# A change to a kernel

A Trainium2 kernel in raw Bass. Each change is traced through the code before it is run; then its result is given, and at the end why.

## The inputs

From the reference program:

~~~python
kernel_name = 'mk_decoder_preln_d2_seqx_r4_84fe50'
~~~

The reference program's inputs, by name, type and shape:

~~~text
x: float32 [8, 256, 512]
ctx_512: float32 [8, 256, 128]
L0_attn_Wq: float32 [512, 512]
L0_attn_bq: float32 [512]
L0_attn_Wk: float32 [512, 512]
L0_attn_bk: float32 [512]
L0_attn_Wv: float32 [512, 512]
L0_attn_bv: float32 [512]
L0_attn_Wo: float32 [512, 512]
L0_attn_bo: float32 [512]
L0_ffn_w_gate: float32 [2048, 512]
L0_ffn_w_up: float32 [2048, 512]
L0_ffn_w_down: float32 [512, 2048]
L1_attn_Wx: float32 [512, 288]
L1_attn_Wg: float32 [512, 512]
L1_attn_bg: float32 [512]
L1_attn_Wo: float32 [512, 512]
L1_attn_A: float32 [32, 128]
L1_attn_Dp: float32 [32]
L1_xattn_Wq: float32 [512, 512]
L1_xattn_Wkv_expand: float32 [1024, 128]
L1_xattn_Wout: float32 [512, 512]
L1_ffn_W: float32 [512, 512]
L1_ffn_gate_w: float32 [8, 512]
L1_ffn_A: float32 [8, 16, 512]
L1_ffn_B: float32 [8, 512, 16]
~~~

## The kernel

This version passes the check below. Parts that the changes do not touch are left out, as marked.

~~~python
from contextlib import ExitStack
import concourse.bass as bass
from concourse import mybir
F32 = mybir.dt.float32
BF16 = mybir.dt.bfloat16
F16 = mybir.dt.float16
FP8 = mybir.dt.float8e4
I32 = mybir.dt.int32
ALU = mybir.AluOpType
ACT = mybir.ActivationFunctionType
AX = mybir.AxisListType
P = 128
EPS = 1e-5
MASKED = -1e30
EXPONENT = 0x7F800000
BLOCK = 32
# ... lines 17 to 22 stand in the diff
        "fnngnhghhghhighfihhfggihhfhhgghhhhiiiii"),
    "pe": (
# ... lines 25 to 85 left out
class Own:
    def __init__(self, engine, sem):
        self.engine, self.sem, self.n = engine, sem, 0
    def __call__(self, instruction):
        instruction.then_inc(self.sem, 1)
        self.n += 1
        return self.n
    def wait(self, mark=None):
        self.engine.wait_ge(self.sem, self.n if mark is None else mark)
class Banks:
# ... lines 96 to 104 stand in the diff
    a = ap.unsqueeze(axis)
    return a.broadcast_to([count if i == axis else n for i, n in enumerate(a.shape)])
class Split:
    def __init__(self, high, low):
        self.high, self.low = high, low
    def view(self, f):
        return Split(f(self.high), f(self.low))
def product_terms(stationary, moving):
    return ((stationary.high, moving.high), (stationary.high, moving.low), (stationary.low, moving.high))
def build(nc, x, ctx_rows, ctx_cols, A, F, M, G, Xd, out):
    B, S, D = x.shape
    DC = D // P
    TT = S // P
    L = ctx_cols.shape[1]
    PAIRS = B // 2
    H1, HD1 = 16, 32
    H2, HD2, KV2 = 32, 16, 8
    I = F["gate"].shape[0]
    FB = I // 512
    FC = I // P
    NH, N = M["Wx_delta"].shape[1] // 2, P
    E, R = 8, 16
    ER = E * R
    assert (S, D, L, DC, TT) == (256, 512, 128, 4, 2) and NH == 32
    top = ExitStack()
    with top:
        def sb(stack, name, shape, dt=F32):
            return stack.enter_context(nc.sbuf_tensor(name, shape, dt))
        numbers = []
        def sem(name):
            semaphore = top.enter_context(nc.semaphore(name))
            numbers.append(semaphore.num)
            return semaphore
# ... lines 138 to 146 left out
        bank = [top.enter_context(nc.psum_tensor(f"bank{i}", [P, 512], F32)) for i in range(8)]
        bank16 = [b[:, :].bitcast(BF16) for b in bank]
        bankh = [b[:, :].bitcast(F16) for b in bank]
        def product(out, pairs, start=True, stop=True):
            terms = [t for pair in pairs for t in product_terms(*pair)]
            for i, (a_, b_) in enumerate(terms):
                last = nc.tensor.matmul(out, a_, b_, start=(start and i == 0), stop=(stop and i == len(terms) - 1))
            return last
        def split_weight(stack, name, shape):
            return Split(sb(stack, name + "_h", shape, F16), sb(stack, name + "_l", shape, F16))
        ident = sb(top, "ident", [P, P])
        ident16 = sb(top, "ident16", [P, P], BF16)
        identh, negative = sb(top, "identh", [P, P], F16), sb(top, "negative", [P, P], F16)
# ... lines 160 to 166 stand in the diff
            own(nc.gpsimd.memset(ident16[:], 0.0))
            own(nc.gpsimd.memset(identh[:], 0.0))
# ... lines 169 to 171 left out
            own(nc.gpsimd.memset(ones_of_four[:], 0.0))
# ... lines 173 to 180 stand in the diff
                                            pattern=[[-1, P]], channel_multiplier=1))
# ... lines 182 to 185 left out
            own.wait()
            return own.n
        class Loader:
            def __init__(self, name, items, stage, before=None):
                self.items = items
                self.stage = stage
                if before is None:
                    self.loaded = [sem(f"{name}_loaded{i}") for i in range(len(stage))]
                    self.high_ready, self.low_ready = sem(f"{name}_high"), sem(f"{name}_low")
# ... lines 195 to 200 left out
            def ready(self, count=None):
                return self.low_ready, self.first + (len(self.items) if count is None else count)
            def staged(self, i):
                dst = self.items[i][0].high
                shape = dst.shape[1:]
                n = 1
                for x_ in shape:
                    n *= x_
                flat = self.stage[i % len(self.stage)][:, 0:n]
                return flat if len(shape) == 1 else flat.rearrange("p (a b) -> p a b", a=shape[0])
            def sp(self, sp, i, free=None):
# ... lines 212 to 215 left out
                if i == 0 and self.before is not None:
                    sp.wait_ge(*self.before.ready())
                if i >= n:
                    sp.wait_ge(self.low_ready, self.first + i - n + 1)
                sp.dma_start(self.staged(i), self.items[i][1]).then_inc(self.loaded[i % n], 16)
            def act(self, act, i):
# ... lines 222 to 224 left out
                nc.scalar.copy(self.items[i][0].high, self.staged(i)).then_inc(self.high_ready, 1)
            def dve(self, dve, i):
# ... lines 227 to 233 stand in the diff
            for n in range(count):
# ... lines 235 to 240 left out
        class RowNorm:
            def __init__(self, st, name, xn, before=None):
# ... lines 243 to 249 left out
                self.var_ready, self.rstd_ready, self.xn_ready = (
                    (before.var_ready, before.rstd_ready, before.xn_ready) if before is not None else
                    (sem(f"{name}_{part}_ready") for part in ("var", "rstd", "xn")))
# ... lines 253 to 270 left out
            def pool_root(self, pool, own, n):
                pool.wait_ge(self.var_ready, n + 1)
                own(nc.gpsimd.tensor_tensor(self.rstd[:], self.var[:], minus_half[:], ALU.pow))
                own.wait()
                nc.gpsimd.tensor_tensor(self.shift[:], self.negative[:], self.rstd[:], ALU.mult
                                        ).then_inc(self.rstd_ready, 1)
            def act_scale(self, act, x, n):
                act.wait_ge(self.rstd_ready, n + 1)
                for t in range(TT):
                    nc.scalar.activation(self.xn[:, t, :], x[:, t, :], ACT.Identity, bias=self.shift[:, t:t + 1],
                                         scale=self.rstd[:, t:t + 1]).then_inc(self.xn_ready, 1)
        class Attention:
            UNITS = 12
            def __init__(self, name, banks, x, wq, wk, wv, wo, buffers, bq=None, bk=None, bv=None, bo=None, context=None,
# ... lines 285 to 289 left out
                self.oc = self.xn[:, :, :].rearrange("p t d -> p (t d)").rearrange("p (c k) -> p c k", c=DC)
                self.p = [self.space[:, (S + P) * i:(S + P) * i + S + P] for i in range(8)]
                self.qk = self.space[:, 0:2 * DC * S].bitcast(F16).rearrange("p (i c k) -> p i c k", i=4, c=DC)
# ... lines 293 to 298 stand in the diff
                self.v_ps, self.v_ready = (for_sems(n) for n in ("v_ps", "v_ready"))
# ... lines 300 to 304 left out
                self.r_ready, self.spread_ps, self.on_ready = (for_sems(n) for n in ("r_ready", "spread_ps", "on_ready"))
# ... lines 306 to 324 left out
            def pe(self, pe, banks, n):
                steps = DC if self.context is None else 1
# ... lines 327 to 338 left out
                for c in range(DC + 2):
# ... lines 340 to 350 left out
                    if c == 0:
# ... lines 352 to 354 left out
                        if n == self.first:
                            pe.wait_ge(*self.weights.ready(2))
# ... lines 357 to 360 left out
                    product(bank[b][:, S:2 * S], [(self.wk.view(lambda t_: t_[:, k, cols]), source(k))
                                                  for k in range(steps)], start=False).then_inc(self.qk_ps, 1)
                    banks.read_by(b, self.qk_ready, DC * n + c + 1)
                for t in range(TT):
                    yield
# ... lines 366 to 382 stand in the diff
                    yield
                    b, j = self.b[(2 + u) % 3], u % 4
                    rows = slice(32 * j, 32 * j + 32)
# ... lines 386 to 420 left out
                for h in range(H1 + 3):
                    if h < H1:
# ... lines 423 to 430 left out
                        at = 4 * (h % 4) + h // 4
# ... lines 432 to 436 left out
                    if h >= 6 and h % 4 == 2:
# ... lines 438 to 440 left out
                        o, sums = self.b[1], self.b[2]
                        banks.take(o)
                        for k, part, first in ((0, slice(0, S), 0), (1, slice(S, S + P), P)):
                            for j in range(4):
                                last = nc.tensor.matmul(bank[o][32 * j:32 * j + 32, first:S], self.v[:, k, 4 * c + j, :],
                                                        self.p[(4 * c + j) % 8][:, part], start=(k == 0), stop=(k == 1))
                        last.then_inc(self.o_ps, 1)
# ... lines 448 to 458 stand in the diff
                for half in range(2):
                    yield
# ... lines 461 to 471 stand in the diff
                for c in range(DC):
                    yield
                    pe.wait_ge(self.ot_ready, 2 * n + c // 2 + 1)
                    for t in range(TT):
                        if t:
                            yield
# ... lines 478 to 483 stand in the diff
                        last = product(bank[b][:, :], [(self.xt.view(lambda t_: t_[:, c, cols]),
                                                        self.wo.view(lambda t_: t_[:, c, :]))],
# ... lines 486 to 489 left out
            def act(self, act, n):
# ... lines 491 to 535 left out
                for h in range(H1 + 5):
                    if h < H1:
# ... lines 538 to 542 left out
                        nc.scalar.activation(self.p[h % 8][:, :], bank[self.b[0]][:, 0:S + P], ACT.Exp,
                                             scale=HD1 ** -0.5).then_inc(self.p_ready, 1)
# ... lines 545 to 554 left out
            def dve(self, dve, own, n):
# ... lines 556 to 563 left out
                for c in range(DC if self.bq is None else 0):
                    yield
                    dve.wait_ge(self.qh_ready, DC * n + c + 1)
                    src = bank[self.b[(2 + c) % 3]][:, :].rearrange("p (i k) -> p i k", i=2)
                    nc.vector.tensor_tensor(self.qk[:, Q_LOW:K_LOW + 1:2, c, :], src,
                                            self.qk[:, Q_HIGH:K_LOW:2, c, :], ALU.subtract).then_inc(self.qk_ready, 1)
# ... lines 570 to 585 left out
                dve.wait_ge(self.nqh_ready, n + 1)
                nc.vector.scalar_tensor_tensor(self.nq.low[:, :], bank[self.b[2]][0:32, 0:S], 1 / RANGE,
# ... lines 588 to 594 stand in the diff
                    dve.wait_ge(self.spread_ps, 2 * n + half + 1)
                    dve.wait_ge(self.o_ready, DC * n + 2 * half + 2)
                    nc.vector.tensor_tensor(self.oc[:, two, :], self.oc[:, two, :],
                                            bank[self.b[half]][:, :].rearrange("p (c k) -> p c k", c=2),
                                            ALU.mult).then_inc(self.on_ready, 1)
                for half in range(2):
# ... lines 601 to 603 left out
                    nc.vector.tensor_tensor(self.xt.low[:, two, :], self.oc[:, two, :], self.xt.high[:, two, :],
                                            ALU.subtract).then_inc(self.ot_ready, 1)
                for t in range(TT):
# ... lines 607 to 612 stand in the diff
            def pool(self, pool, n):
                x = self.x(n)
                if self.bo is not None:
                    yield
# ... lines 617 to 622 stand in the diff
                    yield
# ... lines 624 to 627 left out
            def sp(self, sp, n):
                yield
                sp.wait_ge(self.qk_ready, DC * n + DC)
                if n == self.first:
                    sp.wait_ge(*self.weights.ready())
                if n:
                    sp.wait_ge(self.st_ps, H1 * n)
                for j in range(4):
                    rows = slice(32 * j, 32 * j + 32)
# ... lines 637 to 645 left out
        class Quantised:
            def __init__(self, st, banks, room, gate16, up16, down16):
                self.b = banks
                self.gate16, self.up16, self.down16 = gate16, up16, down16
# ... lines 650 to 656 stand in the diff
                self.units = []
# ... lines 658 to 662 left out
            def sp(self, sp, i):
# ... lines 664 to 666 left out
                src = self.units[i][0]
                sp.dma_start(self.raw[i % 2].rearrange("p (a k) -> p a k", a=src.shape[1]), src
# ... lines 669 to 675 stand in the diff
                mark = own(nc.vector.tensor_reduce(q_max, blocks(y), AX.X, ALU.max, apply_absolute_value=True))
                yield
                own.wait(mark)
                own(nc.vector.tensor_scalar(q_max, q_max, TINY, HUGE, ALU.max, ALU.min))
                own.wait()
                own(nc.vector.tensor_scalar(q_e.bitcast(I32), q_max.bitcast(I32), EXPONENT, None, ALU.bitwise_and))
# ... lines 682 to 688 stand in the diff
                yield
                own.wait(mark)
                mark = own(nc.vector.tensor_scalar(c.bitcast(I32), y.bitcast(I32), EXPONENT, None, ALU.bitwise_and))
                yield
                own.wait(mark)
                mark = own(nc.vector.tensor_scalar(c, c, 1.0, ALIGN / 2, ALU.max, ALU.mult))
                yield
                own.wait(mark)
                mark = own(nc.vector.scalar_tensor_tensor(y, y, 6.0, c, ALU.min, ALU.add))
                yield
                own.wait(mark)
# ... lines 700 to 709 stand in the diff
                for half in range(2):
# ... lines 711 to 714 left out
                    for k in range(8):
                        at = (8 * half + k) * P if name == "down" else (k % 4) * D + (2 * half + k // 4) * P
# ... lines 717 to 719 left out
            def act(self, act, i):
                _, name, g = self.units[i]
                for half in range(2):
                    yield
                    act.wait_ge(self.w_ps, 2 * i + half + 1)
                    src = bank16[self.b[half]]
                    if name == "down":
                        dst = self.down16[:, 8 * half:8 * half + 8, g * P:(g + 1) * P]
                        src = src.rearrange("p (k n) -> p k n", k=8)
                    else:
                        w = self.gate16 if name == "gate" else self.up16
                        dst = w[:, 2 * half:2 * half + 2, g * 512:(g + 1) * 512]
                        src = src.rearrange("p (k n) -> p k n", k=2)
                    nc.scalar.copy(dst, src).then_inc(self.w_ready, 1)
        class Mixing:
# ... lines 735 to 884 left out
            def act(self, act, n):
# ... lines 886 to 916 left out
                for h in range(H2 + 4):
                    if h < H2:
# ... lines 919 to 923 left out
                        nc.scalar.activation(self.p[h % 8], bank[b4[h % 2]][:, :], ACT.Exp,
                                             scale=HD2 ** -0.5).then_inc(s["p_ready"], 1)
# ... lines 926 to 932 left out
            def dve(self, dve, own, n):
                s, b4, x = self.s, self.b, self.x(n)
# ... lines 935 to 956 left out
                for c in range(DC):
# ... lines 958 to 965 left out
                    nc.vector.tensor_tensor(
                        self.xn[:, :, c * P:(c + 1) * P].rearrange("p t (j d) -> p t j d", j=8),
                        o[:, :, :, 0:HD2], broadcast(self.rs[:, :, :], 3, HD2), ALU.mult).then_inc(s["o_ready"], 1)
            def pool(self, pool, n):
# ... lines 970 to 976 left out
                nc.gpsimd.tensor_tensor(x[:, :, :], x[:, :, :], self.xn[:, :, :], ALU.add).then_inc(s["x_done"], 1)
        class Hidden:
            def __init__(self, st, banks, mixing, room, quantised, gate16, up16, down16):
# ... lines 980 to 985 left out
                self.norm = RowNorm(st, "ffn", self.xn)
                self.iq = [room[:, 4096 + 1024 * i:5120 + 1024 * i].bitcast(BF16) for i in range(2)]
# ... lines 988 to 1000 stand in the diff
                own(nc.vector.tensor_scalar(m, m, TINY, HUGE, ALU.max, ALU.min))
                own.wait()
                own(nc.vector.tensor_scalar(e.bitcast(I32), m.bitcast(I32), EXPONENT, None, ALU.bitwise_and))
# ... lines 1004 to 1010 stand in the diff
            def dve_rounded(self, dve, own, at, dst):
                blocks = lambda t_: t_.rearrange("p (n b) -> p n b", b=BLOCK)
# ... lines 1013 to 1019 stand in the diff
                for t in range(TT):
                    yield
# ... lines 1022 to 1026 left out
                    for c in range(DC):
                        at = t * D + c * P
# ... lines 1029 to 1032 left out
                for g in range(TT * FB):
                    yield
                    T, fb, m = g // FB, g % FB, TT * FB * n + g
                    bg_, bu = b4
                    pe.wait_ge(s["xqt_ready"], TT * n + T + 1)
# ... lines 1038 to 1072 left out
            def act(self, act, n):
                s, b4 = self.s, self.b
# ... lines 1075 to 1086 left out
                for T in range(TT):
                    for fb in range(FB):
                        yield
                        g = FB * T + fb
                        m = TT * FB * n + g
# ... lines 1092 to 1098 stand in the diff
                        nc.scalar.copy(self.up[g % 2], bank[b4[1]][:, :]).then_inc(s["up_ready"], 1)
                for T in range(TT):
                    for half in range(2):
# ... lines 1102 to 1106 left out
                        nc.scalar.copy(self.iqt[:, 8 * half:8 * half + 8, :],
                                       bank16[b4[0]].rearrange("p (k n) -> p k n", k=8)).then_inc(s["iqt_ready"], 1)
            def dve(self, dve, own, n):
                s, b4, x = self.s, self.b, self.x(n)
                yield
# ... lines 1112 to 1118 stand in the diff
                    if g < TT * FB:
# ... lines 1120 to 1122 left out
                        nc.vector.scalar_tensor_tensor(self.sg[g % 2], self.sg[g % 2], 1.0, bank[b4[0]][:, :],
                                                       ALU.add, ALU.mult).then_inc(s["silu_ready"], 1)
# ... lines 1125 to 1127 left out
                    T, half = q // 2, q % 2
                    yield
                    dve.wait_ge(s["in_done"], TT * FB * n + 2 * q + 2)
                    if T == 0:
                        dve.wait_ge(s["xqt_ps"], TT * n + TT)
# ... lines 1133 to 1149 stand in the diff
                for g in range(TT * FB):
# ... lines 1151 to 1157 left out
                    nc.gpsimd.tensor_tensor(self.inter[q % 2][:, 512 * (g % 2):512 * (g % 2) + 512],
                                            self.sg[g % 2], self.up[g % 2], ALU.mult).then_inc(s["in_done"], 1)
# ... lines 1160 to 1163 left out
        class States:
# ... lines 1165 to 1190 left out
            def pe(self, pe, banks, n):
# ... lines 1192 to 1197 left out
                if n == 0:
                    pe.wait_ge(*weights_a.ready())
# ... lines 1200 to 1212 left out
                for u in range(self.UNITS):
                    yield
                    b = zb[u % 2]
                    if u == 0:
# ... lines 1217 to 1223 stand in the diff
                        for i, part in enumerate((self.bt.high, self.bt.low)):
                            nc.tensor.matmul(two, identh[:], broadcast(part[:, :], 1, 2), start=(i == 0), stop=False)
# ... lines 1226 to 1231 left out
                for t in range(TT):
                    b = zb[t]
                    for half in range(2):
# ... lines 1235 to 1242 stand in the diff
                    banks.read_by(b, s["gate_ready"], TT * n + t + 1)
            def pe_scan(self, pe, banks, n):
                s, yb = self.s, self.yb
                for g in range(NG):
                    yield
                    G = NG * n + g
# ... lines 1249 to 1255 stand in the diff
                                                self.one_column[:, NH - 1 - g:2 * NH - 1 - g],
# ... lines 1257 to 1428 left out
        class Experts:
# ... lines 1430 to 1504 left out
            def dve(self, dve, own, n):
# ... lines 1506 to 1508 left out
                m1, m2, first = self.m1[:, :], self.m2[:, :], self.first_choice[:, :, :]
# ... lines 1510 to 1559 left out
                for t in range(TT):
                    yield
                    dve.wait_ge(s["y_ps"], TT * n + t + 1)
                    nc.vector.tensor_tensor(x[:, t, :], x[:, t, :], bank[b][:, :], ALU.add).then_inc(s["x_done"], 1)
        XR = [sb(top, f"XR{i}", [P, TT, D]) for i in range(5)]
        row = lambda n: XR[n % 5]
        x_in, stored = ([sem(f"{part}{i}") for i in range(5)] for part in ("x_in", "stored"))
        loaded_row = lambda n: (x_in[n % 5], 16 * (n // 5 + 1))
        split_buffer = lambda st, name, shape: Split(sb(st, name + "H", shape, F16), sb(st, name + "L", shape, F16))
        chunk = lambda w: w.rearrange("(c p) n -> p c n", p=P)
        l0 = ExitStack()
# ... lines 1571 to 1577 stand in the diff
                split_buffer(l0, "attn_NQ", [32, S]), sb(l0, "attn_stack", [P, 2, H1, S], F16),
                sb(l0, "attn_P", [P, 8 * (S + P)]), sb(l0, "attn_RC", [P, S]), RowNorm(l0, "attn", xn)), bq, bk, bv, bo)
# ... lines 1580 to 1582 left out
            down16 = sb(l0, "down16", [P, FC, D], BF16)
            room = sb(l0, "ffn_room", [P, 7168])
# ... lines 1585 to 1591 stand in the diff
        attention_over = (attn.x_done, TT * B)
        mixing_over = (mix.s["x_done"], B)
        hidden_over = (ffn.s["x_done"], TT * B)
        l1 = ExitStack()
        with l1:
            z = sb(l1, "ssm_Z", [P, NH, S])
            w_bc = split_weight(l1, "w_bc", [P, DC, 2 * N])
# ... lines 1599 to 1605 stand in the diff
            first_choice = sb(l1, "first_choice", [P, TT, E])
            pickh = sb(l1, "pickh", [P, NH], F16)
            one_column = sb(l1, "one_column", [P, 2 * NH - 1])
            HG, NG = 4, NH // 4
# ... lines 1610 to 1641 left out
            ct_in, small_in, made, zeros_made = (sem(n) for n in ("ct_in", "small_in", "made", "zeros_made"))
# ... lines 1643 to 1645 left out
            cross = Attention("cross", (4, 5, 6), row, xq_w, xkv_w.view(lambda t_: t_[:, 0:1, :]),
                              xkv_w.view(lambda t_: t_[:, 1:2, :]), xo_w, cross_buffers, context=whole(CT),
                              context_ready=lambda n: (ct_in, 32 * (n - B + 1)), before=attn)
# ... lines 1649 to 1655 stand in the diff
                (whole(xq_w), chunk(M["xq"])), (whole(xo_w), chunk(M["xo"])), (whole(f_w), chunk(G["W"])),
                (whole(f_a), chunk(G["A"])), (whole(f_g), chunk(G["g"])), (whole(f_b), G["B"])],
# ... lines 1658 to 1660 left out
        def load_biases(sp, n):
            yield
            for dst, src in ((bq, A["bq"]), (bk, A["bk"]), (bo, A["bo"].partition_broadcast(P))):
                sp.dma_start(dst[:, :], src).then_inc(small_in, 16)
        def clear_attention(pool, n):
            yield
            pool.wait_ge(*weights_0.ready())
# ... lines 1668 to 1695 left out
        def load_small(sp, n):
            yield
            sp.wait_ge(*attention_over)
            for dst, src in ((A_T, M["A"]), (d_p, M["Dp"].partition_broadcast(P))):
                sp.dma_start(dst[:, :], src).then_inc(small_in, 16)
        def make_columns(pool, n):
            yield
            pool.wait_ge(*attention_over)
            nc.gpsimd.memset(pickh[:], 0.0).then_inc(made, 1)
            nc.gpsimd.memset(one_column[:, 0:NH - 1], 0.0).then_inc(made, 1)
            nc.gpsimd.memset(one_column[:, NH:2 * NH - 1], 0.0).then_inc(made, 1)
            nc.gpsimd.memset(one_column[:, NH - 1:NH], 1.0).then_inc(made, 1)
            at = 4
            for first, fill in ((0, 1.0), (HG, -1.0)):
                for fold in range(2):
                    pool.wait_ge(made, at)
                    nc.gpsimd.affine_select(out=pickh[:, first:], in_=pickh[:, first:], compare_op=ALU.not_equal,
                                            fill=fill, base=-NH * fold, pattern=[[-1, NH - first]],
                                            channel_multiplier=1).then_inc(made, 1)
                    at += 1
# ... lines 1716 to 1721 stand in the diff
            cross.pool_setup(pool)
# ... lines 1723 to 1730 left out
        with nc.Block() as block:
            @block.sync
            def _(sp):
# ... lines 1734 to 1744 left out
                    sp.wait_ge(stored[n % 5], 16 * (n // 5 + 1))
# ... lines 1746 to 1752 stand in the diff
                             in_turn(lambda n: ssm.pe(pe, banks, n)),
# ... lines 1754 to 1758 left out
            def _(act):
# ... lines 1760 to 1771 left out
            def _(dve):
# ... lines 1773 to 1793 left out
            def _(pool):
# ... lines 1795 to 1812 left out
def kernel(**inputs):
# ... lines 1814 to 1818 left out
    def dram(name, a):
        a = np.ascontiguousarray(a)
        arrays[name] = a
        return nc.dram_tensor(name, a.shape, mybir.dt.from_np(a.dtype), kind="ExternalInput").ap()
    w = {k: np.asarray(v) for k, v in inputs.items()}
    B, S, D = w["x"].shape
    x = dram("x", w["x"])
# ... lines 1826 to 1833 stand in the diff
         "Wg": dram("m_wg", w["L1_attn_Wg"]), "bg": dram("m_bg", w["L1_attn_bg"]), "Wo": dram("m_wo", w["L1_attn_Wo"]),
         "A": dram("m_A", w["L1_attn_A"].T), "Dp": dram("m_dp", w["L1_attn_Dp"]),
# ... lines 1836 to 1845 left out
~~~

## The check

Each version is built for the chip and then run in the instruction-level simulator with its race detector on. The run must end, and the outputs must be finite and agree with the reference within bounds. A version can fail by a data race, a semaphore race, a deadlock, NaN or inf, wrong values, a read of memory that it has not written, or a refusal by the build. The simulator fills memory that was never written with NaN and refuses most reads of bytes that still belong to an earlier tile. The race detector takes semaphore waits and drains, with what follows from them, as order. Queue order serves between TensorE's matmuls and transposes, except in the row-tile case below; on another engine it does not order a compute instruction's write after an earlier compute instruction's read, whatever the distance. It also counts as data races, when nothing orders them, two engines on one PSUM bank and 32-partition quadrant, reads included; two matmuls from different row tiles of one tiling mode into one bank and quadrant; and two Pool instructions in which different Q7 cores both read or both write the same 16 partitions, the cores being counted from each operand's start partition. A wait on an engine's compute instruction covers its earlier compute instructions. Most reads of SBUF or PSUM bytes last written under another tensor's name are refused, padding included.

## Change 1, to the kernel above

~~~diff
--- before.py
+++ after.py
@@ -17,6 +17,9 @@
 TINY, HUGE = 2.0 ** -100, 2.0 ** 120
 RANGE = 256.0
 ALIGN = 1.5 * 2.0 ** 23
+WEIGHT, ROWS = 0.25, 16.0
+GATE = WEIGHT * ROWS
+DOWN = WEIGHT * ROWS * GATE * GATE / 2
 TURNS0 = {
     "sp": (
         "ekakcekalkkaabebeeaccbebeebccbececebcbeccccbcbdaccbcdacbccdacbbcccccdccbbcdmffmmcjmmmccdcfnnnddf"
@@ -96,9 +99,13 @@
     def __init__(self, engine):
         self.engine, self.reader = engine, {}
     def take(self, *banks):
+        last = {}
         for b in banks:
             if b in self.reader:
-                self.engine.wait_ge(*self.reader.pop(b))
+                signal, value = self.reader.pop(b)
+                last[signal.num] = (signal, max(value, last.get(signal.num, (signal, value))[1]))
+        for signal, value in last.values():
+            self.engine.wait_ge(signal, value)
     def read_by(self, b, sem, value):
         self.reader[b] = (sem, value)
 def broadcast(ap, axis, count):
@@ -160,7 +167,7 @@
         hide_qk = sb(top, "hide_qk", [P, P], BF16)
         minus_half = sb(top, "minus_half", [P, TT])
         Q_HIGH, Q_LOW, K_HIGH, K_LOW = range(4)
-        ones_of_four = sb(top, "ones_of_four", [P, DC, 32])
+        ones_of_four = sb(top, "ones_of_four", [P, 2 * DC, 32])
         done_dve, done_pool = sem("done_dve"), sem("done_pool")
         def make_constants(own):
             own(nc.gpsimd.memset(ident[:], 0.0))
@@ -173,8 +180,8 @@
             own.wait()
             own(nc.gpsimd.memset(ones_of_four[:, 0, :], 1.0))
             own.wait()
-            own(nc.gpsimd.memset(ones_of_four[:, 0, 1:DC], 0.0))
-            for i in range(1, DC):
+            own(nc.gpsimd.memset(ones_of_four[:, 0, 1:2 * DC], 0.0))
+            for i in range(1, 2 * DC):
                 own(nc.gpsimd.memset(ones_of_four[:, i, i:i + 1], 1.0))
             for m in (ident, ident16, identh):
                 own(nc.gpsimd.affine_select(out=m[:], in_=m[:], compare_op=ALU.not_equal, fill=1.0, base=0,
@@ -227,7 +234,9 @@
                 yield
                 w = self.items[i][0]
                 dve.wait_ge(self.high_ready, self.first + i + 1)
-                nc.vector.tensor_tensor(w.low, self.staged(i), w.high, ALU.subtract).then_inc(self.low_ready, 1)
+                rows = slice(P - w.low.shape[0], P)
+                nc.vector.tensor_tensor(w.low, self.staged(i)[rows], w.high[rows], ALU.subtract
+                                        ).then_inc(self.low_ready, 1)
         def whole(w):
             return w.view(lambda t_: t_[:, :, :] if len(t_.shape) == 3 else t_[:, :])
         def in_turn(part, count=B):
@@ -293,6 +302,8 @@
                 self.rest, self.first = (3, 0) if before is None else (6, B)
                 self.weights = weights
                 self.ql_ps = sem(f"{name}_ql_ps") if bq is not None else None
+                self.vo_ps, self.vo_done = ((sem(f"{name}_{part}") for part in ("vo_ps", "vo_done"))
+                                            if bv is not None else (None, None))
                 for_sems = lambda part: sem(f"{name}_{part}") if before is None else before.signals[part]
                 self.xt_ps, self.xh_ready, self.xt_ready = (for_sems(n) for n in ("xt_ps", "xh_ready", "xt_ready"))
                 self.qk_ps, self.qh_ready, self.qk_ready = (for_sems(n) for n in ("qk_ps", "qh_ready", "qk_ready"))
@@ -366,17 +377,14 @@
                     b = self.b[t]
                     cols = slice(t * P, (t + 1) * P)
                     if n == self.first and t == 0 and self.bv is not None:
-                        pe.wait_ge(*self.weights.ready(4))
+                        pe.wait_ge(*self.weights.ready(3))
                     banks.take(b)
-                    if self.bv is not None:
-                        for i, part in enumerate((self.bv.high, self.bv.low)):
-                            nc.tensor.matmul(bank[b][:, :], identh[:], part[:, :], start=(i == 0), stop=False)
                     for k in range(steps):
                         if k:
                             yield
                         last = product(bank[b][:, :], [(source(k).view(lambda t_: t_[:, cols]),
                                                         self.wv.view(lambda t_: t_[:, k, :]))],
-                                       start=(self.bv is None and k == 0), stop=(k == steps - 1))
+                                       start=(k == 0), stop=(k == steps - 1))
                     last.then_inc(self.v_ps, 1)
                     banks.read_by(b, self.v_ready, TT * n + t + 1)
                 for u in range(self.UNITS):
@@ -448,11 +456,11 @@
                         banks.read_by(o, self.o_ready, DC * n + c + 1)
                         if c == 0:
                             banks.take(sums)
-                        for k, part, first in ((0, slice(0, S), 0), (1, slice(S, S + P), P)):
+                        for i, t in enumerate((0, 1, 1)):
                             for j in range(4):
-                                last = nc.tensor.matmul(bank[sums][32 * j:32 * j + 32, first:S], ones_of_four[:, c, :],
-                                                        self.p[(4 * c + j) % 8][:, part], start=(c == 0 and k == 0),
-                                                        stop=(c == DC - 1 and k == 1))
+                                last = nc.tensor.matmul(bank[sums][32 * j:32 * j + 32, 0:P], ones_of_four[:, 2 * c + t, :],
+                                                        self.p[(4 * c + j) % 8][:, i * P:(i + 1) * P],
+                                                        start=(c == 0 and i == 0), stop=(c == DC - 1 and i == 2))
                         last.then_inc(self.pv_done, 1)
                         if c == DC - 1:
                             banks.read_by(sums, self.r_ready, n + 1)
@@ -461,11 +469,11 @@
                     b = self.b[half]
                     pe.wait_ge(self.r_ready, n + 1)
                     banks.take(b)
-                    for i in range(2):
+                    for i in range(2 * TT):
                         for j in range(4):
-                            at = 32 * j + 2 * half + i
-                            last = nc.tensor.matmul(bank[b][32 * j:32 * j + 32, i * S:(i + 1) * S],
-                                                    ident[:, at:at + 1].broadcast_to([P, HD1]), self.rc[:, :],
+                            at = 32 * j + 2 * TT * half + i
+                            last = nc.tensor.matmul(bank[b][32 * j:32 * j + 32, i * P:(i + 1) * P],
+                                                    ident[:, at:at + 1].broadcast_to([P, HD1]), self.rc[:, 0:P],
                                                     start=True, stop=True)
                     last.then_inc(self.spread_ps, 1)
                     banks.read_by(b, self.on_ready, 2 * n + half + 1)
@@ -478,6 +486,12 @@
                         b = self.b[(2 + t) % 3]
                         if n == self.first and c == 0 and t == 0 and self.bv is not None:
                             pe.wait_ge(*self.weights.ready())
+                        if n == self.first and c == 2 and t == 0 and self.bv is not None:
+                            banks.take(self.b[1])
+                            product(bank[self.b[1]][:, :], [
+                                (self.bv.view(lambda t_: t_[:, k:k + 1].broadcast_to([P, P])),
+                                 self.wo.view(lambda t_: t_[:, k, :])) for k in range(DC)]).then_inc(self.vo_ps, 1)
+                            banks.read_by(self.b[1], self.vo_done, 2)
                         if c == 0:
                             banks.take(b)
                         cols = slice(t * P, (t + 1) * P)
@@ -588,7 +602,7 @@
                                                self.nq.high[:, :], ALU.mult, ALU.subtract).then_inc(self.nq_ready, 1)
                 yield
                 dve.wait_ge(self.pv_done, DC * n + DC)
-                nc.vector.reciprocal(self.rc[:, :], bank[self.b[2]][:, 0:S]).then_inc(self.r_ready, 1)
+                nc.vector.reciprocal(self.rc[:, 0:P], bank[self.b[2]][:, 0:P]).then_inc(self.r_ready, 1)
                 for half in range(2):
                     yield
                     two = slice(2 * half, 2 * half + 2)
@@ -607,6 +621,13 @@
                     yield
                     if self.bo is not None and t == 0:
                         dve.wait_ge(self.bias_done, n + 1)
+                    if self.bv is not None and n == self.first and t == 0:
+                        dve.wait_ge(self.vo_ps, 1)
+                        nc.vector.tensor_tensor(x[:, :, :], x[:, :, :], broadcast(bank[self.b[1]][:, :], 1, TT), ALU.add
+                                                ).then_inc(self.vo_done, 1)
+                        nc.vector.tensor_tensor(self.bo[:, :], self.bo[:, :], bank[self.b[1]][:, :], ALU.add
+                                                ).then_inc(self.vo_done, 1)
+                        dve.wait_ge(self.vo_done, 2)
                     dve.wait_ge(self.y_ps, TT * n + t + 1)
                     nc.vector.tensor_tensor(x[:, t, :], x[:, t, :], bank[self.b[(2 + t) % 3]][:, :],
                                             ALU.add).then_inc(self.x_done, 1)
@@ -617,6 +638,8 @@
                     pool.wait_ge(self.norm.xn_ready, TT * n + TT)
                     if n == 0:
                         pool.wait_ge(small_in, 48)
+                    if n == 1:
+                        pool.wait_ge(self.vo_done, 2)
                     nc.gpsimd.tensor_tensor(x[:, :, :], x[:, :, :], broadcast(self.bo[:, :], 1, TT),
                                             ALU.add).then_inc(self.bias_done, 1)
                 for h in range(H1):
@@ -650,7 +673,7 @@
                 self.raw = [room[:, 2048 * i:2048 * i + 2048] for i in range(2)]
                 self.c = room[:, 4096:6144]
                 self.w16 = room[:, 6144:7168].bitcast(BF16)
-                self.q_max, self.q_e, self.q_inv, self.q_sc = (
+                self.q_max, self.q_e, self.q_inv, _ = (
                     sb(st, f"w_{part}", [P, 2048 // BLOCK])[:, :] for part in ("max", "e", "inv", "sc"))
                 self.raw_in = [sem(f"w_raw_in{i}") for i in range(2)]
                 self.w16_ready, self.w_ps, self.w_ready = (sem(f"w_{part}") for part in ("w16", "ps", "ready"))
@@ -669,7 +692,7 @@
                              ).then_inc(self.raw_in[i % 2], 16)
             def dve(self, dve, own, i):
                 y, c = self.raw[i % 2], self.c
-                q_max, q_e, q_inv, q_sc = self.q_max, self.q_e, self.q_inv, self.q_sc
+                q_max, q_e, q_inv = self.q_max, self.q_e, self.q_inv
                 blocks = lambda t_: t_.rearrange("p (n b) -> p n b", b=BLOCK)
                 yield
                 dve.wait_ge(self.raw_in[i % 2], 16 * (i // 2 + 1))
@@ -682,7 +705,6 @@
                 own.wait()
                 mark = own(nc.vector.tensor_scalar(q_inv.bitcast(I32), q_e.bitcast(I32), -1.0, float(256 << 23),
                                                    ALU.mult, ALU.add))
-                scaled = own(nc.vector.tensor_scalar(q_sc, q_e, 0.25, None, ALU.mult))
                 yield
                 own.wait(mark)
                 mark = own(nc.vector.tensor_tensor(blocks(y), blocks(y), broadcast(q_inv, 2, BLOCK), ALU.mult))
@@ -700,10 +722,9 @@
                 mark = own(nc.vector.tensor_tensor(y, y, c, ALU.subtract))
                 yield
                 own.wait(mark)
-                own.wait(scaled)
                 if i:
                     dve.wait_ge(self.w_ps, 2 * i)
-                nc.vector.scalar_tensor_tensor(blocks(self.w16), blocks(y), -6.0, broadcast(q_sc, 2, BLOCK), ALU.max,
+                nc.vector.scalar_tensor_tensor(blocks(self.w16), blocks(y), -6.0, broadcast(q_e, 2, BLOCK), ALU.max,
                                                ALU.mult).then_inc(self.w16_ready, 1)
             def pe(self, pe, banks, i):
                 name = self.units[i][1]
@@ -988,13 +1009,13 @@
                 self.iqt = room[:, 6144:7168].bitcast(BF16).rearrange("p (f k) -> p f k", f=FC)
                 self.xq = sb(st, "ffn_XQ", [P, DC, S], BF16)
                 self.z8 = sb(st, "ffn_Z8", [P, 1024], FP8)
-                self.m, self.e, self.inv, self.sc = (sb(st, f"ffn_{part}", [P, 1024 // BLOCK])
+                self.m, self.e, self.inv, _ = (sb(st, f"ffn_{part}", [P, 1024 // BLOCK])
                                                      for part in ("m", "e", "inv", "sc"))
                 names = ("th_ready", "z_ready", "q_ready", "xqt_ps", "xqt_ready", "gu_ps", "silu_ready", "up_ready", "in_done",
                          "iqt_ps", "iqt_ready", "down_ps", "x_done")
                 self.s = {part: sem(f"ffn_{part}") for part in names}
-            def dve_quantise(self, dve, own, src, back):
-                m, e, inv, sc = (t_[:, :] for t_ in (self.m, self.e, self.inv, self.sc))
+            def dve_quantise(self, dve, own, src):
+                m, e, inv = (t_[:, :] for t_ in (self.m, self.e, self.inv))
                 blocks = lambda t_: t_.rearrange("p (n b) -> p n b", b=BLOCK)
                 own(nc.vector.tensor_reduce(m, blocks(src), AX.X, ALU.max, apply_absolute_value=True))
                 own.wait()
@@ -1004,7 +1025,6 @@
                 own.wait()
                 own(nc.vector.tensor_scalar(inv.bitcast(I32), e.bitcast(I32), -1.0, float(250 << 23),
                                             ALU.mult, ALU.add))
-                own(nc.vector.tensor_scalar(sc, e, back, None, ALU.mult))
                 own.wait()
                 nc.vector.tensor_tensor(blocks(self.z8[:, :]), blocks(src), broadcast(inv, 2, BLOCK), ALU.mult,
                                         saturate=False).then_inc(self.s["z_ready"], 1)
@@ -1013,7 +1033,7 @@
                 dve.wait_ge(self.s["z_ready"], at + 1)
                 own(nc.vector.tensor_scalar(dst, self.z8[:, :], 7.5 / 64, -7.5 / 64, ALU.min, ALU.max))
                 own.wait()
-                nc.vector.tensor_tensor(blocks(dst), blocks(dst), broadcast(self.sc[:, :], 2, BLOCK), ALU.mult
+                nc.vector.tensor_tensor(blocks(dst), blocks(dst), broadcast(self.e[:, :], 2, BLOCK), ALU.mult
                                         ).then_inc(self.s["q_ready"], 1)
             def pe(self, pe, banks, n):
                 s, b4 = self.s, self.b
@@ -1092,7 +1112,7 @@
                         act.wait_ge(s["gu_ps"], 2 * m + 1)
                         if m >= 2:
                             act.wait_ge(s["in_done"], m - 1)
-                        nc.scalar.activation(self.sg[g % 2], bank[b4[0]][:, :], ACT.Tanh, scale=0.5
+                        nc.scalar.activation(self.sg[g % 2], bank[b4[0]][:, :], ACT.Tanh, scale=GATE / 2
                                              ).then_inc(s["th_ready"], 1)
                         yield
                         act.wait_ge(s["gu_ps"], 2 * m + 2)
@@ -1112,7 +1132,7 @@
                 dve.wait_ge(self.norm.xn_ready, TT * n + TT)
                 if n:
                     dve.wait_ge(s["iqt_ps"], 4 * n - 2)
-                self.dve_quantise(dve, own, self.xn[:, :, :].rearrange("p t d -> p (t d)"), 16.0)
+                self.dve_quantise(dve, own, self.xn[:, :, :].rearrange("p t d -> p (t d)"))
                 yield
                 self.dve_rounded(dve, own, 5 * n, self.iq[0][:, 0:1024])
                 for g in range(TT * FB + 2):
@@ -1133,17 +1153,17 @@
                     elif n:
                         dve.wait_ge(s["iqt_ps"], 4 * n)
                     dve.wait_ge(s["q_ready"], 5 * n + q + 1)
-                    self.dve_quantise(dve, own, self.inter[q % 2], 8.0)
+                    self.dve_quantise(dve, own, self.inter[q % 2])
                     yield
                     self.dve_rounded(dve, own, 5 * n + q + 1, self.iq[T][:, 1024 * half:1024 * half + 1024])
                     if q == 3:
                         yield
                         dve.wait_ge(s["down_ps"], TT * n + 1)
-                        nc.vector.tensor_tensor(x[:, 0, :], x[:, 0, :], bank[b4[1]][:, :], ALU.add
+                        nc.vector.scalar_tensor_tensor(x[:, 0, :], bank[b4[1]][:, :], DOWN, x[:, 0, :], ALU.mult, ALU.add
                                                 ).then_inc(s["x_done"], 1)
                 yield
                 dve.wait_ge(s["down_ps"], TT * n + 2)
-                nc.vector.tensor_tensor(x[:, 1, :], x[:, 1, :], bank[b4[1]][:, :], ALU.add
+                nc.vector.scalar_tensor_tensor(x[:, 1, :], bank[b4[1]][:, :], DOWN, x[:, 1, :], ALU.mult, ALU.add
                                         ).then_inc(s["x_done"], 1)
             def pool(self, pool, n):
                 s = self.s
@@ -1217,7 +1237,7 @@
                         pe.wait_ge(s["bl_ready"], n + 1)
                         pe.wait_ge(s["db_ready"], n + 1)
                         if n == 0:
-                            pe.wait_ge(self.made, 9)
+                            pe.wait_ge(self.made, 12)
                     banks.take(b)
                     if u < 2:
                         two = bank[b][:, :].rearrange("p (h t) -> p h t", h=2)
@@ -1235,8 +1255,7 @@
                         yield
                         if half == 0:
                             banks.take(b)
-                            for i, part in enumerate((self.g_b.high, self.g_b.low)):
-                                nc.tensor.matmul(bank[b][:, :], identh[:], part[:, :], start=(i == 0), stop=False)
+                            nc.tensor.matmul(bank[b][:, :], two_rows[:], self.g_b[:, :], start=True, stop=False)
                         last = product(bank[b][:, :], self.rows_times(self.xt, t, self.w_g, half), start=False,
                                        stop=(half == 1))
                     last.then_inc(s["gate_ps"], 1)
@@ -1249,7 +1268,7 @@
                     if g == 0:
                         banks.take(yb)
                     if G == 0:
-                        pe.wait_ge(self.made, 9)
+                        pe.wait_ge(self.made, 12)
                     pe.wait_ge(s["hc_ready"], G + 1)
                     for i in range(HG):
                         last = nc.tensor.matmul(bank[yb][32 * i:32 * i + 32, 0:S],
@@ -1571,7 +1590,8 @@
         with l0:
             wq, wk, wv, wo = (split_weight(l0, f"l0_{n}", [P, DC, D]) for n in ("wq", "wk", "wv", "wo"))
             bq, bk = (sb(l0, f"l0_{n}", [P, DC]) for n in ("bq", "bk"))
-            bv, bo = split_weight(l0, "l0_bv", [P, D]), sb(l0, "l0_bo", [P, D])
+            bv, bo = split_weight(l0, "l0_bv", [P, DC]), sb(l0, "l0_bo", [P, D])
+            sb(l0, "l0_rest", [P, D - DC])
             xn = sb(l0, "attn_XN", [P, TT, D])
             attn = Attention("attn", (0, 1, 2), row, wq, wk, wv, wo, (
                 xn, split_buffer(l0, "attn_X", [P, DC, S]), sb(l0, "attn_V", [P, TT, H1, HD1]), sb(l0, "attn_NM", [P, TT, 32]),
@@ -1585,7 +1605,7 @@
             quantised = Quantised(l0, (6, 7), room[:, :], gate16, up16, down16)
             ffn = Hidden(l0, (6, 7), mix, room[:, :], quantised, gate16, up16, down16)
             weights_0 = Loader("l0w", [(whole(w), chunk(A[n])) for w, n in ((wq, "Wq"), (wk, "Wk"), (wv, "Wv"))]
-                               + [(whole(bv), A["bv"].partition_broadcast(P)), (whole(wo), chunk(A["Wo"]))],
+                               + [(whole(bv), A["bv"]), (whole(wo), chunk(A["Wo"]))],
                                [attn.stack[:, i, :, :].rearrange("p h k -> p (h k)").bitcast(F32) for i in range(2)]
                                + [attn.space[:, 0:2048]])
             attn.weights = weights_0
@@ -1599,7 +1619,9 @@
             w_db = split_weight(l1, "w_db", [P, DC, 2 * NH])
             w_g = split_weight(l1, "w_g", [P, DC, D])
             w_o = split_weight(l1, "w_o", [P, DC, D])
-            g_b = split_weight(l1, "gate_bias", [P, D])
+            g_b = sb(l1, "gate_bias", [P, D], F16)
+            two_rows = sb(l1, "two_rows", [P, P], F16)
+            sb(l1, "rest_b", [P, D - P], F16)
             xkv_w = split_weight(l1, "xkv_w", [P, 2, D])
             A_T = sb(l1, "A_T", [P, NH])
             d_p = sb(l1, "d_p", [P, NH])
@@ -1649,7 +1671,7 @@
             lora = Experts(l1, 7, row1, f_w, f_a, f_g, f_b, first_choice)
             weights_a = Loader("l1a", [
                 (whole(w_bc), chunk(M["Wx_bc"])), (whole(w_db), chunk(M["Wx_delta"])), (whole(w_g), chunk(M["Wg"])),
-                (whole(g_b), M["bg"].partition_broadcast(P)), (whole(w_o), chunk(M["Wo"])),
+                (Split(g_b[:, :], g_b[P // 2:P, :]), M["bg"].partition_broadcast(P)), (whole(w_o), chunk(M["Wo"])),
                 (whole(xkv_w), M["xkv"].rearrange("p (a n) -> p a n", a=2))],
                 [z[:, 8 * i:8 * i + 8, :].rearrange("p h t -> p (h t)") for i in range(3)], weights_0)
             weights_f = Loader("l1f", [
@@ -1715,7 +1737,11 @@
                     at += 1
             pool.wait_ge(made, at)
             nc.gpsimd.memset(db[2 * NH:P, :], 0.0).then_inc(made, 1)
-            pool.wait_ge(made, at + 1)
+            nc.gpsimd.memset(two_rows[:], 0.0).then_inc(made, 1)
+            pool.wait_ge(made, at + 2)
+            for i in range(2):
+                nc.gpsimd.memset(two_rows[P // 2 * i:P // 2 * i + 1, :], 1.0).then_inc(made, 1)
+            pool.wait_ge(made, at + 4)
         def clear_cross(pool, n):
             yield
             pool.wait_ge(*weights_f.ready())
@@ -1746,7 +1772,7 @@
             @block.tensor
             def _(pe):
                 banks = Banks(pe)
-                pe.wait_ge(done_pool, 17)
+                pe.wait_ge(done_pool, 21)
                 side_by_side(TURNS0["pe"], in_turn(lambda n: attn.pe(pe, banks, n)), in_turn(lambda n: mix.pe(pe, banks, n)),
                              in_turn(lambda i: quantised.pe(pe, banks, i), units),
                              in_turn(lambda n: ffn.pe(pe, banks, n)),
@@ -1826,8 +1852,8 @@
     ctx_rows = dram("ctx_rows", w["ctx_512"])
     ctx_cols = dram("ctx_cols", w["ctx_512"].transpose(0, 2, 1))
     A = {n: dram(f"a_{n}", w[f"L0_attn_{n}"].T) for n in ("Wq", "Wk", "Wv", "Wo")}
-    A |= {n: dram(f"a_{n}", w[f"L0_attn_{n}"].reshape(D // P, P).T) for n in ("bq", "bk")}
-    A |= {n: dram(f"a_{n}", w[f"L0_attn_{n}"]) for n in ("bv", "bo")}
+    A |= {n: dram(f"a_{n}", w[f"L0_attn_{n}"].reshape(D // P, P).T) for n in ("bq", "bk", "bv")}
+    A["bo"] = dram("a_bo", w["L0_attn_bo"])
     F = {n: dram(f"f_{n}", w[f"L0_ffn_w_{n}"]) for n in ("gate", "up", "down")}
     NS = w["L1_attn_A"].shape[1]
     M = {"Wx_bc": dram("m_bc", w["L1_attn_Wx"][:, :2 * NS]), "Wx_delta": dram("m_db", np.tile(w["L1_attn_Wx"][:, 2 * NS:], (1, 2))),
~~~

### Trace

1. The hunks, in order.
- New constants: `GATE` = 0.25·16 = 4, `DOWN` = 4·4·4/2 = 32.
- `Banks.take` merges waits per semaphore to the highest value.
- `ones_of_four` grows to [P, 8, 32], with four more memsets.
- `Loader.dve` subtracts over the last `w.low.shape[0]` partitions.
- New semaphores `vo_ps` and `vo_done`.
- The `bv` seed matmuls leave the V product; the wait becomes `ready(3)`.
- Row sums go to `bank[sums][.., 0:P]` and the spread runs 4×4 matmuls of P columns.
- A one-time product bv·Wo goes into `bank[self.b[1]]`.
- The reciprocal covers `0:P`.
- VectorE adds bv·Wo into `x` and `bo`; Pool waits on `vo_done` at n = 1.
- `q_sc` and `sc` are dropped; Tanh uses `GATE / 2`, the down add uses `DOWN`.
- `made` 9 → 12; the gate bias comes from one matmul with `two_rows` and `g_b`.
- `bv` becomes [P, DC], with filler tensors `l0_rest` and `rest_b`.
- `two_rows` memsets; `done_pool` 17 → 21; the host reshapes `bv`.

2. `Banks.take`. Two banks waiting on one semaphore at values a and b now give one `wait_ge` at max(a, b), which implies both.

3. `done_pool`. The loop `range(1, 2 * DC)` issues 7 memsets in place of 3, so 17 + 4 = 21 matches. The memsets to `[:, 0, 1:8]` and `[:, i, i:i + 1]` follow `own.wait()` and touch disjoint bytes. Slice 0 holds ones in column 0 and in columns 8 to 31; slice i holds ones in column i only.

4. Row sums. `self.p` holds key tile 0 for queries 0:256 in columns 0:256, and key tile 1 for queries 128:256 in columns 256:384. With `(0, 1, 1)`: i = 0 sends queries 0:128 to row 2c, and i = 1 and i = 2 both add queries 128:256 to row 2c + 1. For c = 0 these are rows 0 and 1, for c = 3 rows 6 and 7 of each quadrant. `start=(c == 0 and i == 0)` fires once per quadrant j, before any accumulation there. Rows 8 to 31 receive a positive sum from slice 0, so the reciprocal over `0:P` is finite on all 128 partitions. A NaN there would spread through the `ident` product, and the ones in columns 8 to 31 prevent it.

5. Spread. `at = 32j + 4·half + i` equals 32j + 2c + t with c = 2·half + i // 2 and t = i % 2. The output columns i·128 are (c − 2·half)·256 + t·128, the layout of `"p (c k) -> p c k", c=2`. For half = 1, i = 3: row 7, c = 3, t = 1, columns 384:512. Each matmul has `start=True, stop=True` on its own columns, and nothing accumulates.

6. Scales. The weights lose 0.25 and the rows lose 16, so gate and up come out as true/4. Tanh with scale 2 gives tanh(true/2). The product (th + 1)·gate·up was 2·inter and is now 2·inter/16. The quantised value scales with it exactly, being a power of two, unless a block maximum falls below `TINY`. The old operand was z·e·8 and the new one is z·e/16, a ratio of 128. The down weight is 4 times larger. The correction is 128/4 = 32 = `DOWN`. The dropped `own.wait(scaled)` guarded only `q_sc`; `q_e` and `e` are waited on before their first read. The rewrite of `e` follows `own.wait()` on the later `tensor_reduce`, and a wait on an engine's compute instruction covers its earlier compute instructions, including the read of `e`.

7. `made`. Four memsets and four selects give 8, `db` gives 9, the `two_rows` clear gives 10 = `at + 2`, and the two row memsets give 12 = `at + 4`. TensorE waits for 12, the final value. The row memsets sit on partitions 0 and 64, which are different 16-partition groups.

8. Gate bias. ScalarE writes the high part to all of `g_b`. After `high_ready`, VectorE overwrites partitions 64:128 in place with staged − high; both inputs start at partition 64. `two_rows` has ones on rows 0 and 64, so the product is high + low. Question: is `made` ≥ 12 seen before the gate matmul? The wait stands at `u == 0, n == 0` in the same `pe` function, before the `for t` loop. Sizes are kept: 1024 + 256 + 768 = 2048 bytes against 2 × 1024 before; `bv` 8 + 8 plus `l0_rest` 2032 = 2048, apart from alignment. The allocator's rounding is left out of the listing. `two_rows` is written after `attention_over`, the same wait that guards `pickh`.

9. The bv·Wo product. `weights.ready()` at c = 0 covers `bv` and `wo`. Softmax rows sum to one, so adding bv·Wo after the output projection is equal. In the output loop b = `self.b[2]` for t = 0 and `self.b[0]` for t = 1, so `self.b[1]` holds no open group. `banks.take(self.b[1])` pops `on_ready` ≥ 2 from half = 1. The next writer waits for `vo_done` ≥ 2 through `read_by`. VectorE waits on `vo_ps`, which TensorE issues at c = 2, needing only `ot_ready` ≥ 2, given earlier on VectorE. No cycle is visible in the printed lines.

10. `x` and `bo` at n = 0. Pool reads `bo` and writes `x`, then raises `bias_done`. VectorE waits for `bias_done` ≥ 1 before adding to `x` and rewriting `bo`, which orders the write after Pool's read. The two VectorE adds write different tensors and read one PSUM input each. `dve.wait_ge(self.vo_done, 2)` orders the per-t add to `x`. For n = 1 Pool waits for `vo_done` ≥ 2, and later rows follow that wait on the same queue. Row 0 gets bo + vo in two parts, rows from 1 on get the merged `bo`. Question: can Pool at n = 1 block work that row 0 needs? `in_turn` finishes Pool's row 0 first. The turn strings that interleave other streams are left out. No `yield` was added or removed, and Pool already waits there on `xn_ready` for row 1.

11. Removed waits. `ready(4)` became `ready(3)`, which covers wq, wk and wv, all that the V product reads. The `bv` load is [128, 4], made contiguous by `np.ascontiguousarray`, with 16 bytes per partition; `staged` takes `[:, 0:4]`. The stationary operand `t_[:, k:k + 1].broadcast_to([P, P])` is an F16 SBUF read with step 0; the Trainium skill does not say whether the build allows it, and the step-0 `ident` operand is a hint in the code.

12. Weighing. No fault follows from the printed lines: counts, indices and scales agree. The riskiest new access is the VectorE rewrite of `self.bo`, closed by `dve.wait_ge(self.bias_done, n + 1)` before it and `pool.wait_ge(self.vo_done, 2)` after it. Remaining risks are the broadcast F16 operand, shifted addresses and the unseen interleaving. The forecast is a pass.

Verdict before the run: it passes the check (chance of passing: 74 in 100).

### Result

The version failed with a data race.

~~~text
RaceCondition: Serialization hazard (Pool instruction with Q7 core 0 writing SBUF partitions 64-79 then Pool instruction with Q7 core 4 writing SBUF partitions 64-79): the earlier instruction is Pool instruction #279 and engine Pool is only synchronized with Pool instructions through #278 when the current instruction issues; two Q7 cores both reading, or both writing, the same 16 SBUF partitions at the same time can corrupt data and hang the Pool engine (seen on trn2 hardware). Make the Pool engine wait for the earlier instruction's completion before it issues the current one.
Earlier instruction:
I-22470 :  PL Memset wait:S[made]>=8 out=[dt.float16@ssm_db_set+16384:[[256, 64], [1, 256]]] mode=Const constant=0  update:S[made]++1
Current instruction:
I-22471 :  PL Memset out=[dt.float16@two_rows_set:[[128, 128], [1, 128]]] mode=Const constant=0  update:S[made]++1
~~~

## Trying a fix

The earlier instruction, Pool #279, is the memset of `db[2 * NH:P, :]`. With NH = 32 it starts at partition 64, and cores are counted from there, so core 0 writes 64-79. The current one clears all of `two_rows`; counted from 0, its core 4 writes 64-79. Different tensors do not matter. The wait `made` >= 8 covers Pool only through #278. The change put the new clear where `pool.wait_ge(made, at + 1)` stood and moved the wait behind it as `at + 2`. A repair can make Pool see increment 9 before the clear; restoring `at + 1` there does that and keeps the total of 12. The row memsets follow the `at + 2` wait and use core 0 on groups 0-15 and 64-79. The added `ones_of_four` memsets all start at partition 0, so neither place repeats the slip.

~~~diff
--- before.py
+++ after.py
@@ -1738,4 +1738,5 @@
             pool.wait_ge(made, at)
             nc.gpsimd.memset(db[2 * NH:P, :], 0.0).then_inc(made, 1)
+            pool.wait_ge(made, at + 1)
             nc.gpsimd.memset(two_rows[:], 0.0).then_inc(made, 1)
             pool.wait_ge(made, at + 2)
~~~

With `at` = 8 the new wait asks for 9, which the `db` memset itself supplies, so cores 0 and 4 no longer overlap on partitions 64-79 and Pool cannot block on it. No increment is added: 10 and 12 still match the later waits. The remaining risk is a second fault behind the first, in the gate bias, the shifted addresses or the numerical values, none of which this message tests. A pass is the likelier outcome. Chance of passing: 80 in 100.

The patched version passed the check.

The run confirms that wait 9 between the `db` memset and the `two_rows` clear ends the reported race and that no further fault shows in the check; the patched version was not run on a chip. The patch cures the fault with a real order and gives up only the overlap of those two memsets. Nothing of the change is lost. Its other hunks pass together; none was tested alone.

## Why change 1 failed

The rule that decides the case comes from the check's statement: two Pool instructions in which different Q7 cores, counted from each operand's start partition, write the same 16 partitions race when nothing orders them, whatever tensors they name. In the earlier kernel the `db` memset was the last Pool instruction of `make_columns`, and the wait right behind it held back every later one.

The message says that such an overlap can corrupt data and hang the Pool engine, as seen on trn2 hardware. The Trainium skill, GPSIMD Engine Reference, confirms that consecutive Pool instructions are no barrier between cores.

The trace in hindsight. Step 7 left out the deciding test. It counted `made` correctly (8, 9, 10, 12) and then tested only one pair: "The row memsets sit on partitions 0 and 64, which are different 16-partition groups." The pair one line higher, the `db` memset and the `two_rows` clear, was counted but never tested for order. The step gives no reason why that pair would need no wait, although the diff shows `pool.wait_ge(made, at + 1)` removed and a new Pool instruction in its position.

Step 1 recorded the hunk only as "`two_rows` memsets", and step 11, "Removed waits", omitted this wait. Step 3 closed the `ones_of_four` memsets on "disjoint bytes", which is not the test for this hazard; they are safe from this hazard because all start at partition 0. Step 12's "No fault follows from the printed lines" is false, and so is its naming of the `self.bo` rewrite as the riskiest new access: that one was ordered, and the `two_rows` clear was not. The patched version puts back the one wait that these steps passed over.

To carry over. When a Pool instruction is added or a Pool wait is moved, compare the start partition and range of each pair of Pool instructions left with no drain between them and no wait that covers the earlier one. Partitions that both instructions write, or both read, from different start partitions need a completion wait or an explicit drain when the start partitions assign them to different cores, even on different tensors.
